# A change to a kernel

A Trainium2 kernel in raw Bass. Each change is traced through the code before it is run; then its result is given, and at the end why.

## The inputs

From the reference program:

~~~python
kernel_name = 'mk_seq_preln_d1_jaxref_r8_be3f04'
_drawn_inputs = setup_inputs
def setup_inputs(seed: int=0):
    np.random.seed(seed)
    _w = jnp.asarray
    def _L0_attn_setup():
        import jax, jax.numpy as jnp
        import numpy as np
        D_INNER, DT_RANK, D_STATE = (256, 64, 16)
        B_SZ, L = (2, 128)
        key = jax.random.key(seed)
        ks = jax.random.split(key, 4)
        x = jax.random.normal(ks[0], (B_SZ, L, D_INNER), dtype=jnp.float32)
        W_xproj = jax.random.normal(ks[1], (DT_RANK + 2 * D_STATE, D_INNER), dtype=jnp.float32) * (1.0 / np.sqrt(D_INNER))
        W_dt = jax.random.normal(ks[2], (D_INNER, DT_RANK), dtype=jnp.float32) * (1.0 / np.sqrt(DT_RANK))
        b_dt = jax.random.normal(ks[3], (D_INNER,), dtype=jnp.float32) * 0.01
        A_log = jnp.log(jnp.broadcast_to(jnp.arange(1, D_STATE + 1, dtype=jnp.float32), (D_INNER, D_STATE)))
        D = jnp.ones((D_INNER,), dtype=jnp.float32)
        return {'x': x, 'W_xproj': W_xproj, 'W_dt': W_dt, 'b_dt': b_dt, 'A_log': A_log, 'D': D}
    _L0_attn_in = _L0_attn_setup()
    def _L0_ffn_setup():
        import jax, jax.numpy as jnp
        import numpy as np
        B, S, D_IN, D_OUT, E = (4, 128, 256, 256, 32)
        MASK_DENSITY = 0.3
        THRESH = 0.5
        key = jax.random.key(seed)
        k_x, k_w, k_m, k_r = jax.random.split(key, 4)
        x = jax.random.normal(k_x, (B, S, D_IN), dtype=jnp.float32)
        bound = np.sqrt(1.0 / D_IN) * np.sqrt(3.0)
        weight = jax.random.uniform(k_w, (D_OUT, D_IN), minval=-bound, maxval=bound, dtype=jnp.float32)
        scale = jnp.ones((D_OUT,), dtype=jnp.float32)
        expert_masks = (jax.random.uniform(k_m, (E, D_OUT, D_IN)) < MASK_DENSITY).astype(jnp.float32)
        router_w = 0.01 * jax.random.normal(k_r, (E, D_IN), dtype=jnp.float32)
        return {'x': x, 'weight': weight, 'scale': scale, 'expert_masks': expert_masks, 'router_w': router_w}
    _L0_ffn_in = _L0_ffn_setup()
    _d = {'L0_attn_x': _L0_attn_in['x'], 'L0_attn_W_xproj': _L0_attn_in['W_xproj'], 'L0_attn_W_dt': _L0_attn_in['W_dt'], 'L0_attn_b_dt': _L0_attn_in['b_dt'], 'L0_attn_A_log': _L0_attn_in['A_log'], 'L0_attn_D': _L0_attn_in['D'], 'L0_ffn_weight': _L0_ffn_in['weight'], 'L0_ffn_scale': _L0_ffn_in['scale'], 'L0_ffn_expert_masks': _L0_ffn_in['expert_masks'], 'L0_ffn_router_w': _L0_ffn_in['router_w']}
    _x0 = _d['L0_attn_x']
    _d['L0_attn_x'] = jax.random.normal(jax.random.fold_in(jax.random.key(seed), 1), (2, 1024, 256), dtype=_x0.dtype)
    del _x0
    return _d
def setup_inputs(seed=0):
    import zlib
    import numpy as np
    out = dict(_drawn_inputs(seed))
    spreads = {'L0_attn_D': (1.0, 0.2), 'L0_ffn_scale': (1.0, 0.2)}
    factors = {'L0_attn_b_dt': 8.0}
    for name, (base, spread) in spreads.items():
        noise = np.random.default_rng([zlib.crc32(name.encode()), seed]).standard_normal(out[name].shape)
        drawn = base * np.exp(spread * noise) if base else spread * noise
        out[name] = jnp.asarray(drawn.astype(out[name].dtype))
    for name, factor in factors.items():
        out[name] = (out[name] * factor).astype(out[name].dtype)
    return out
~~~

## The kernel

This version passes the check below. Parts that the changes do not touch are left out, as marked.

~~~python
import concourse.bass as bass
from concourse import mybir
from contextlib import ExitStack
P = 128
B, L, D = 2, 1024, 256
R, N = 64, 16
E = 32
T = B * L
TB = T // P
LB = L // P
DH = D // P
HC = 512
LH = L // HC
M = 64
TILES = 64
SLOTS = TILES * M
BLOCKS = SLOTS // P
# ... lines 18 to 24 stand in the diff
    i32 = mybir.dt.int32
    ALU, ACT, AX = mybir.AluOpType, mybir.ActivationFunctionType, mybir.AxisListType
    xs = nc.dram_tensor("sorted_tokens", (SLOTS, 2 * D), fp16, kind="Internal").ap()
    ys = nc.dram_tensor("sorted_outputs", (SLOTS, D), fp32, kind="Internal").ap()
    ctx = ExitStack()
    with ctx:
        def sb(name, shape, dt=fp32):
            return ctx.enter_context(nc.sbuf_tensor(name, shape, dt))
        def sem(name):
            return ctx.enter_context(nc.semaphore(name))
        cst = sb("cst", [P, C_END])
        ident = cst[:, C_ID:C_ID + P]
# ... lines 37 to 39 left out
        pick = sb("pick", [96, E], bf16)
        x_sb = sb("x_sb", [P, TB, D])
        xn = sb("xn", [P, TB, D])
        xnT = sb("xnT", [P, DH, T])
        delta = sb("delta", [P, DH, T])
        u = sb("u", [P, DH, T])
# ... lines 46 to 52 stand in the diff
        scale_bc = sb("scale_bc", [P, D])
        wxT = sb("wxT", [P, DH, 96])
        wdT = sb("wdT", [R, D])
        rwT = sb("rwT", [P, DH, E])
        wqT = sb("wqT", [P, DH, D])
        diag_d = sb("diag_d", [P, DH, P])
        bc3 = sb("bc3", [96, T], bf16)
        st = sb("st", [P, TB, 6])
        mv = sb("mv", [P, TB, 2])
        ve = sb("ve", [P, TB])
        lnv = sb("lnv", [P, TB])
        r0 = sb("r0", [P, TB])
        rr = sb("rr", [P, TB])
        rt = sb("rt", [P, TB])
        rstd = sb("rstd", [P, TB])
        dA = sb("dA", [P, 2, DH, L])
        bx = sb("bx", [P, DH, L])
        h = sb("h", [P, 2, DH, L])
        prod = sb("prod", [P, 2, DH, L])
        cb = sb("cb", [P, 2, L])
        mask_sb = sb("mask_sb", [P, 4, DH, D])
        wT = sb("wT", [P, E, DH, D], fp16)
        flat = "p a h l -> p (a h l)"
        before = prod[:, :, :, :].rearrange(flat)
# ... lines 77 to 79 left out
        rw_nat = before[0:E, 1280:1280 + D]
        wd_nat = before[:, 1536:1536 + DH * R].rearrange("p (h r) -> p h r", h=DH)
        early = mask_sb[:, :, :, :].rearrange(flat)
        bc_rest = early[:, 0:HC]
        bc_mid = early[:, HC:HC + HC // 2].bitcast(bf16)
        bc_low = early[:, HC + HC // 2:2 * HC].bitcast(bf16)
        capped = early[:, 2 * HC:4 * HC].rearrange("p (s c) -> p s c", s=2)
# ... lines 87 to 93 stand in the diff
        xsT = bx[:, :, :].bitcast(fp16).rearrange("p h (b q t) -> p h b q t", q=4, t=P)[:, :, 0:2, :, :]
# ... lines 95 to 114 stand in the diff
        yacc = bank[:, 0:4, :].rearrange("p (h c) n -> p h (c n)", h=DH)
        b_ps = bank[:, 4:6, :].rearrange("p c n -> p (c n)")
        c_ps = bank[:, 6, :]
        w_ps = bank[:, 7, :]
# ... lines 119 to 127 left out
        s_wsb = sem("weights_evacuated")
        s_amul = sem("a_exp_ready")
        s_a = sem("a_ready")
        s_ve = sem("variance_ready")
        s_lnv = sem("log_variance_ready")
        s_r0 = sem("rstd_guess")
        s_xn = sem("xn_ready")
# ... lines 135 to 144 stand in the diff
        s_delta = sem("delta_ready")
        s_u = sem("u_ready")
        s_diag = sem("diag_ready")
        s_dve = sem("dve_step")
        s_bready = sem("b_ready")
        s_cready = sem("c_ready")
        s_cevac = sem("c_evacuated")
# ... lines 152 to 159 left out
        s_yps = sem("y_transposed")
        s_x1 = sem("x1_ready")
        s_xn2 = sem("xn2_ready")
        s_hi = sem("high_parts_ready")
# ... lines 164 to 169 stand in the diff
        s_oh = sem("onehot_ready")
        s_rank = sem("ranks_ready")
        s_pos = sem("positions_ready")
        s_te = sem("tile_experts_ready")
# ... lines 174 to 180 left out
        s_gath = [sem(f"gathered{q}") for q in range(4)]
        s_res = sem("result_ready")
        s_out = sem("result_stored")
# ... lines 184 to 190 stand in the diff
        def _(sp):
            for q in range(4):
                sp.dma_start(x_sb[:, 4 * q:4 * q + 4, :], x_v[:, q // 2, 4 * (q % 2):4 * (q % 2) + 4, :]).then_inc(s_x[q], 16)
# ... lines 194 to 200 left out
            sp.dma_start(xs.rearrange("(t p) c -> p t c", p=P),
                         zero[:, :].unsqueeze(1).to_broadcast([P, BLOCKS, 2 * D])).then_inc(s_zeroed, 16)
            def load_mask(e, j):
                sp.dma_start(mask_sb[:, j, :, :], masks[bass.ds(e, 1), :, :].rearrange("e (h p) i -> p (e h) i", p=P)
                             ).then_inc(s_mask[j], 16)
            sp.wait_ge(s_delta, B * DH * LH)
            sp.wait_ge(s_bc3, B * LH)
            for j in range(4):
                load_mask(j, j)
            with sp.Fori(1, E // 4) as i:
# ... lines 211 to 214 left out
            sp.wait_ge(s_scat, 16 * TB)
# ... lines 216 to 219 left out
            for q in range(Q4):
                sp.wait_ge(s_res, 4 * q + 4)
                sp.dma_start(out_v[:, q // 2, 4 * (q % 2):4 * (q % 2) + 4, :], res[:, 4 * q:4 * q + 4, :]).then_inc(s_out, 16)
            sp.wait_ge(s_out, 16 * Q4)
        @block.gpsimd
        def _(pool):
            pool.memset(zero[:, :], 0.0).then_inc(s_zero, 1)
            def products(k, j, head=False):
                pool.wait_ge(s_cevac, k * 2 + 2)
                for dh in range(DH):
                    pool.wait_ge(s_scan, k * 2 + (dh + 1))
                    if not head:
                        pool.wait_ge(s_sum, k * 2 + (dh - 3))
                    pool.tensor_tensor(prod[:, j, dh, :], h[:, j, dh, :], cb[:, j, :], ALU.mult).then_inc(s_prod, 1)
            for j in range(2):
                products(j, j, head=True)
            with pool.Fori(1, B * N // 2) as i:
                for j in range(2):
                    products(i * 2 + j, j)
            for q in range(Q4):
                pool.wait_ge(s_hi, q + 1)
                pool.tensor_tensor(hl[:, 4 * q:4 * q + 4, D:2 * D], xn[:, 4 * q:4 * q + 4, :],
                                   hl[:, 4 * q:4 * q + 4, 0:D], ALU.subtract).then_inc(s_lo, 1)
            pool.wait_ge(s_zeroed, 16)
            pool.wait_ge(s_lo, Q4)
            pool.wait_ge(s_pos, 1)
            for t in range(TB):
                pool.indirect_dma_start(xs, bass.IndirectOffsetOnAxis(ap=pos[:, t:t + 1], axis=0),
                                        hl[:, t, :], None).then_inc(s_scat, 16)
            for j in range(2):
                pool.wait_ge(s_ys[j], 16 * (QUADS // 2))
            for t in range(TB):
                pool.indirect_dma_start(ytok[:, t, :], None, ys,
                                        bass.IndirectOffsetOnAxis(ap=pos[:, t:t + 1], axis=0)).then_inc(s_gath[t // 4], 16)
        @block.scalar
        def _(act):
            act.dma_start(cst[:, :], consts).then_inc(s_early, 16)
            act.dma_start(wx_nat[:, :], w_xproj).then_inc(s_early, 16)
            act.dma_start(wd_nat[:, :, :], w_dt.rearrange("(h p) r -> p h r", p=P)).then_inc(s_early, 16)
            act.dma_start(bdt[:, :], b_dt.rearrange("(h p) -> p h", p=P),
# ... lines 260 to 264 left out
            wd_ps, wx_ps, rw_ps = bank[0:R, 6, 0:D], bank[:, 6, D:D + DH * 96], bank[:, 6, HC - DH * E:HC]
            act.wait_ge(s_wps, 1)
            act.activation(wxT[:, :, :], wx_ps.rearrange("p (h k) -> p h k", h=DH), ACT.Copy).then_inc(s_wsb, 1)
            act.activation(wdT[:, :], wd_ps, ACT.Copy).then_inc(s_wsb, 1)
# ... lines 269 to 273 left out
            def xnT_out(b, q, src):
                act.wait_ge(s_xnps, DH * LH * b + q + 1)
                dh, c = q % DH, q // DH
# ... lines 277 to 283 stand in the diff
                act.activation(capped[:, s, :], capped[:, s, :], ACT.Exp).then_inc(s_exp, 1)
                act.wait_ge(s_exp, n)
                act.activation(capped[:, s, :], capped[:, s, :], ACT.Ln, bias=1.0).then_inc(s_soft, 1)
            rstd_guess(1, slice(0, LB))
            for q in range(DH * LH):
                xnT_out(0, q, bank[:, q, :])
# ... lines 290 to 296 stand in the diff
            act.activation(wqT[:, :, :], bank[:, 7, :].rearrange("p (h o) -> p h o", h=DH), ACT.Copy).then_inc(s_wsb, 1)
            act.activation(ident16[:, :], ident, ACT.Copy).then_inc(s_cast, 1)
            act.activation(tri_bf[:, :], cst[:, C_TRI:C_TRI + P], ACT.Copy).then_inc(s_cast, 1)
            act.activation(ones_bf[:, :], cst[:, C_ONE:C_ONE + P], ACT.Copy).then_inc(s_cast, 1)
            act.wait_ge(s_a, 1)
            act.wait_ge(s_delta, DH * LH)
            def c_rows(k, j, head=False):
                if not head:
                    act.wait_ge(s_prod, k * 2 - 2)
                for c in range(LH):
                    act.wait_ge(s_cready, k * 2 + (c + 1))
                    act.activation(cb[:, j, c * HC:(c + 1) * HC], c_ps, ACT.Copy).then_inc(s_cevac, 1)
            def decays(b, n, k, j, head=False):
                for dh in range(DH):
                    if not head:
                        act.wait_ge(s_scan, k * 2 + (dh - 3))
                    act.activation(dA[:, j, dh, :], delta[:, dh, b * L:(b + 1) * L], ACT.Exp,
                                   scale=a_neg[:, dh, bass.ds(n, 1)]).then_inc(s_da, 1)
            def y_out(b):
# ... lines 316 to 333 stand in the diff
                    c_rows(i * 2 + j, j)
            act.wait_ge(s_delta, B * DH * LH)
# ... lines 336 to 348 stand in the diff
                act.wait_ge(s_xn2, 4 * q + 4)
                act.activation(hl[:, 4 * q:4 * q + 4, 0:D], xn[:, 4 * q:4 * q + 4, :], ACT.Copy).then_inc(s_hi, 1)
# ... lines 351 to 356 stand in the diff
            def quad_out(q, j, head=False):
                act.wait_ge(s_tps, q + 1)
                if not head:
                    act.wait_ge(s_mm, q - 1)
                act.activation(xsT[:, j, :, :, :].rearrange("p b q t -> p (b q t)"), bank[:, j, :].bitcast(fp16),
                               ACT.Copy).then_inc(s_tsb, 1)
            def store(q, j):
                act.wait_ge(s_ysb, q + 1)
                act.dma_start(ys_v[bass.ds(q, 1)].rearrange("q p t d -> p (q t) d"), ys_sb[:, j, :, :]).then_inc(s_ys[j], 16)
            quad_out(0, 0, head=True)
            quad_out(1, 1, head=True)
            with act.Fori(1, QUADS // 2) as i:
# ... lines 369 to 371 left out
            for q in range(QUADS - 2, QUADS):
                store(q, q % 2)
        @block.vector
        def _(dve):
            step = [0]
            def then_next(ins):
                step[0] += 1
                ins.then_inc(s_dve, 1)
                dve.wait_ge(s_dve, step[0])
            def norm_stats(blocks):
                for t in range(blocks.start, blocks.stop):
                    if x_wait and t % 4 == 0:
                        dve.wait_ge(s_x[t // 4], 16)
                    last = dve.bn_stats(st[:, t, :], x_sb[:, t, :])
                then_next(last)
                for t in range(blocks.start, blocks.stop):
                    last = dve.bn_aggr(mv[:, t, :], st[:, t, :])
                then_next(last)
                dve.tensor_scalar(ve[:, blocks], mv[:, blocks, 1], EPS, None, ALU.add).then_inc(s_ve, 1)
            def norm_apply(n, blocks, done):
                dve.wait_ge(s_r0, n)
                then_next(dve.tensor_tensor(rr[:, blocks], r0[:, blocks], r0[:, blocks], ALU.mult))
                then_next(dve.tensor_tensor(rt[:, blocks], rr[:, blocks], ve[:, blocks], ALU.mult))
                then_next(dve.tensor_scalar(rr[:, blocks], rt[:, blocks], -0.5, 1.5, ALU.mult, ALU.add))
                then_next(dve.tensor_tensor(rstd[:, blocks], rr[:, blocks], r0[:, blocks], ALU.mult))
# ... lines 397 to 424 stand in the diff
            norm_stats(slice(0, LB))
            dve.wait_ge(s_early, 16 * EARLY)
            dve.wait_ge(s_amul, 1)
            dve.tensor_scalar(a_neg[:, :, :], a_exp[:, :, :], -1.0, None, ALU.mult).then_inc(s_a, 1)
            norm_apply(1, slice(0, LB), s_xn)
            then_next(dve.tensor_tensor(pick[:, :], ident[0:96, 0:32], ident[0:96, 32:64], ALU.add))
            dve.tensor_tensor(pick[:, :], pick[:, :], ident[0:96, 64:96], ALU.add).then_inc(s_diag, 1)
            dve.wait_ge(s_late, 16 * LATE)
            then_next(dve.tensor_scalar(w_neg[:, :, :], w_nat[:, :, :], -0.25, None, ALU.is_lt))
# ... lines 434 to 447 stand in the diff
                rows = slice(b * L, (b + 1) * L)
                dve.wait_ge(s_bready, k + 1)
                for dh in range(DH):
                    if not (head and j == 0):
                        dve.wait_ge(s_scan, k * 2 + (dh - 1))
                    dve.tensor_tensor(bx[:, dh, :], b_ps, u[:, dh, rows], ALU.mult).then_inc(s_bx, 1)
                for dh in range(DH):
                    dve.wait_ge(s_bx, k * 2 + (dh + 1))
                    dve.wait_ge(s_da, k * 2 + (dh + 1))
                    if not head:
                        dve.wait_ge(s_prod, k * 2 + (dh - 3))
                    dve.tensor_tensor_scan(h[:, j, dh, :], dA[:, j, dh, :], bx[:, dh, :], 0.0,
                                           ALU.mult, ALU.add).then_inc(s_scan, 1)
                    if between is not None:
                        expert_weight(between + dh)
            def expert_weight(e):
# ... lines 464 to 480 stand in the diff
            dve.wait_ge(s_u, B * DH * LH)
            dve.wait_ge(s_wsb, 4)
            with dve.Fori(0, N // 2) as i:
                for j in range(2):
                    scans(1, i * 2 + (N + j), j, between=i * 4 + 2 * j)
            x_wait = False
            for half in range(2):
                for g in range(2 * half, 2 * half + 2):
                    dve.wait_ge(s_yps, g + 1)
                    four = x_sb[:, 4 * g:4 * g + 4, :].rearrange("p t d -> p (t d)")
                    dve.tensor_tensor(four, bank[:, 2 * g:2 * g + 2, :].rearrange("p c n -> p (c n)"), four, ALU.add).then_inc(s_x1, 1)
                dve.wait_ge(s_x1, 2 * half + 2)
                norm_stats(slice(half * LB, (half + 1) * LB))
            for half in range(2):
                norm_apply(3 + half, slice(half * LB, (half + 1) * LB), s_xn2)
            logits = bank[:, 4, :].rearrange("p (t e) -> p t e", e=E)
            dve.wait_ge(s_logit, 1)
            then_next(dve.tensor_reduce(mx[:, :], logits, AX.X, ALU.max))
            dve.tensor_tensor(diff[:, :, :], logits, mx[:, :].unsqueeze(2).to_broadcast([P, TB, E]), ALU.subtract).then_inc(s_diff, 1)
            dve.wait_ge(s_diff, 1)
            from_end = cst[:, C_RE:C_RE + E].unsqueeze(1).to_broadcast([P, TB, E])
            then_next(dve.scalar_tensor_tensor(cand[:, :, :], diff[:, :, :], 0.0, from_end, ALU.is_equal, ALU.mult))
            then_next(dve.tensor_reduce(first[:, :], cand[:, :, :], AX.X, ALU.max))
            dve.tensor_tensor(oh[:, :, :], from_end, first[:, :].unsqueeze(2).to_broadcast([P, TB, E]), ALU.is_equal).then_inc(s_oh, 1)
            dve.wait_ge(s_ex, 1)
# ... lines 506 to 515 stand in the diff
                                               bank[:, 5, :].rearrange("p (t e) -> p t e", e=E), ALU.mult, ALU.add))
            then_next(dve.tensor_tensor(where[:, :, :], where[:, :, :], oh[:, :, :], ALU.mult))
            then_next(dve.tensor_reduce(pos_f[:, :], where[:, :, :], AX.X, ALU.add))
            dve.tensor_copy(pos[:, :], pos_f[:, :]).then_inc(s_pos, 1)
            then_next(dve.tensor_tensor(past[:, :, :], incl[:, :].unsqueeze(1).to_broadcast([P, TILES, E]),
                                        cst[:, C_TILE:C_TILE + TILES].unsqueeze(2).to_broadcast([P, TILES, E]), ALU.is_le))
            then_next(dve.tensor_reduce(te_f[:, :], past[:, :, :], AX.X, ALU.add))
            dve.tensor_scalar(te[:, :], te_f[:, :], float(E - 1), None, ALU.min).then_inc(s_te, 1)
            def scaled(q, j, stored=None):
# ... lines 525 to 527 left out
                dve.tensor_tensor(ys_sb[:, j, :, :], bank[0:M, 2 + 2 * j:4 + 2 * j, :].rearrange("p c (t d) -> p (c t) d", d=D),
                                  scale_bc[0:M, :].unsqueeze(1).to_broadcast([M, 4, D]), ALU.mult).then_inc(s_ysb, 1)
            for j in range(2):
                scaled(j, j)
            with dve.Fori(1, QUADS // 2) as i:
                for j in range(2):
                    scaled(i * 2 + j, j, stored=i * 16)
            for t in range(TB):
                if t % 4 == 0:
                    dve.wait_ge(s_gath[t // 4], 16 * 4)
                dve.scalar_tensor_tensor(res[:, t, :], ytok[:, t, :], top_w[:, t:t + 1], x_sb[:, t, :],
                                         ALU.mult, ALU.add).then_inc(s_res, 1)
        @block.tensor
        def _(pe):
            wd_ps, wx_ps, rw_ps = bank[0:R, 6, 0:D], bank[:, 6, D:D + DH * 96], bank[:, 6, HC - DH * E:HC]
            pe.wait_ge(s_early, 16 * EARLY)
            for dh in range(DH):
                pe.transpose(wx_ps[:, 96 * dh:96 * dh + 96], wx_nat[:, dh * P:(dh + 1) * P], ident[0:96, 0:96])
            for dh in range(DH):
                mm = pe.transpose(wd_ps[:, dh * P:(dh + 1) * P], wd_nat[:, dh, :], ident)
            mm.then_inc(s_wps, 1)
            def turn_xn(b, q, dst):
                dh, c = q % DH, q // DH
                for t in range(4):
                    blk = b * LB + 4 * c + t
                    pe.wait_ge(s_xn, blk + 1)
                    mm = pe.transpose(dst[:, t * P:(t + 1) * P], xn[:, blk, dh * P:(dh + 1) * P], ident)
                mm.then_inc(s_xnps, 1)
            def project(b, c, dst):
                cols = slice(b * L + c * HC, b * L + (c + 1) * HC)
                pe.wait_ge(s_xnsb, DH * LH * b + DH * (c + 1))
                for dh in range(DH):
                    mm = pe.matmul(dst[0:96, :], wxT[:, dh, :], xnT[:, dh, cols], start=(dh == 0), stop=(dh == DH - 1))
                mm.then_inc(s_xd, 1)
# ... lines 562 to 568 stand in the diff
            for c in range(LH):
                project(0, c, bank[:, 4 + c, :])
            pe.wait_ge(s_xnsb, DH * LH)
            for q in range(DH * LH):
                delta_in(0, q, bank[:, q, :])
            pe.wait_ge(s_wq, 1)
            for dh in range(DH):
                pe.transpose(rw_ps[:, E * dh:E * dh + E], rw_nat[:, dh * P:(dh + 1) * P], ident[0:E, 0:E])
            for ic in range(DH):
                for oc in range(DH):
# ... lines 579 to 623 stand in the diff
                    pe.wait_ge(s_wt, e)
                for ic in range(DH):
                    for oc in range(DH):
                        mm = pe.transpose(w_ps[:, ic * D + oc * P:ic * D + (oc + 1) * P],
                                          mask_sb[:, j, oc, ic * P:(ic + 1) * P], ident)
                mm.then_inc(s_mps, 1)
            def skip_term(b):
                for dh in range(DH):
                    for c in range(LH):
                        cols = slice(b * L + c * HC, b * L + (c + 1) * HC)
                        pe.matmul(yacc[:, dh, c * HC:(c + 1) * HC], diag_d[:, dh, :], xnT[:, dh, cols],
                                  start=True, stop=False, skip_group_check=True)
            def sums(k, j, dh, last=False):
                pe.wait_ge(s_prod, k * 2 + (dh + 1))
                for c in range(LH):
# ... lines 639 to 677 stand in the diff
            pe.wait_ge(s_yT, DH * B)
            for g in range(Q4):
                for t in range(4):
                    for dh in range(DH):
                        blk = 4 * g + t
# ... lines 683 to 688 stand in the diff
                        pe.wait_ge(s_x1, Q4)
                    if q >= 2:
                        pe.wait_ge(s_x2T, q - 1)
                    for t in range(4):
                        pe.wait_ge(s_xn2, 4 * q + t + 1)
                        for dh in range(DH):
                            mm = pe.transpose(bank[:, 2 * (q % 2) + dh, t * P:(t + 1) * P],
                                              xn[:, 4 * q + t, dh * P:(dh + 1) * P], ident)
# ... lines 697 to 707 stand in the diff
            for t in range(TB):
                pe.matmul(bank[:, 6, 0:E], ones_bf[:, :], oh[:, t, :], start=(t == 0), stop=(t == TB - 1))
            pe.matmul(bank[:, 5, :], tri_bf[:, :], oh_f, start=True, stop=False, skip_group_check=True)
            for s in range(1, TB):
                mm = pe.matmul(bank[:, 5, s * E:], ones_bf[:, :], oh_f[:, 0:(TB - s) * E], start=False,
                               stop=(s == TB - 1), skip_group_check=True)
            mm.then_inc(s_rank, 1)
            pe.wait_ge(s_te, 1)
            def turn(q, s, times, src, head=False):
                j = s % 2
                pe.wait_ge(s_xs[s // 2], times)
                if not head:
                    pe.wait_ge(s_tsb, q - 1)
                tps = bank[:, j, :].bitcast(fp16)
                for blk in range(2):
                    for part in range(4):
# ... lines 724 to 752 stand in the diff
    import numpy as np
    c = np.zeros((P, C_END), np.float32)
    c[:, C_ID:C_ID + P] = np.eye(P)
# ... lines 756 to 762 stand in the diff
    import numpy as _np
    import concourse.bacc as _bacc
    from concourse import mybir as _mybir
# ... lines 766 to 772 left out
    args.append(nc.dram_tensor("out_0_dram", (B, L, D), _mybir.dt.float32, kind="ExternalOutput").ap())
# ... lines 774 to 776 left out
~~~

## The check

Each version is built for the chip and then run in the instruction-level simulator with its race detector on. The run must end, and the outputs must be finite and agree with the reference within bounds. A version can fail by a data race, a semaphore race, a deadlock, NaN or inf, wrong values, a read of memory that it has not written, or a refusal by the build. The simulator fills memory that was never written with NaN and refuses most reads of bytes that still belong to an earlier tile.

## Change 1, to the kernel above

~~~diff
--- before.py
+++ after.py
@@ -18,7 +18,7 @@
 QUADS = TILES // 4
 LOADS = QUADS // 2
 EPS = 1e-5
-C_ID, C_TRI, C_ONE, C_RE, C_CNT, C_TILE, C_END = 0, 128, 256, 384, 416, 448, 512
+C_ID, C_TRI, C_ONE, C_RE, C_TILE, C_END = 0, 128, 256, 384, 416, 480
 def selective_scan_then_routed_ternary_ffn(nc, x, w_xproj, w_dt, b_dt, a_log, d_skip,
                                            weight, scale, masks, router_w, consts, out):
     fp32, fp16, bf16 = mybir.dt.float32, mybir.dt.float16, mybir.dt.bfloat16
@@ -46,7 +46,8 @@
         yT = xn[:, :, :].rearrange("p t d -> p (t d)").rearrange("p (h l) -> p h l", h=DH)
         bdt = sb("bdt", [P, DH])
         dsk = sb("dsk", [P, DH])
-        low = sb("low", [R, L])
+        xd = sb("xd", [96, L])
+        zb = sb("zb", [P, 2, HC])
         alog = sb("alog", [P, DH, N])
         a_exp = sb("a_exp", [P, DH, N])
         a_neg = sb("a_neg", [P, DH, N])
@@ -87,7 +88,6 @@
         after = dA[:, :, :, :].rearrange(flat)
         diff, ex, cand, where = (after[:, n * TB * E:(n + 1) * TB * E].rearrange("p (t e) -> p t e", t=TB)
                                  for n in range(4))
-        over = after[:, 4 * TB * E:4 * TB * E + E * (T // M)].rearrange("p (e k) -> p e k", e=E)
         past = mask_sb[:, :, :, :].rearrange(flat).rearrange("p (t e) -> p t e", e=E)
         xs_sb = [v[:, :, :, :].rearrange(flat).bitcast(fp16).rearrange("p (g t c) -> p g t c", g=LOADS // 2, t=4)
                  for v in (h, prod)]
@@ -95,20 +95,20 @@
         ys_sb = cb[0:M, :, :].rearrange("p j (t d) -> p j t d", d=D)
         hl = delta[:, :, :].bitcast(fp16).rearrange("p h (t c) -> p (h t) c", c=2 * D)
         xn2T = u
+        logitsT = after[0:E, 4 * TB * E:4 * TB * E + T]
         ytok = xnT[:, :, :].rearrange("p h (t c) -> p (h t) c", c=D)
         res = yT[:, :, :].rearrange("p h (t c) -> p (h t) c", c=D)
         mx = sb("mx", [P, TB])
         se = sb("se", [P, TB])
+        spare = bx[:, 1, L // 2:L]
         top_w = sb("top_w", [P, TB])
         first = sb("first", [P, TB])
-        oh = sb("oh", [P, TB, E], bf16)
-        cnt = sb("cnt", [P, E])
-        ntile = sb("ntile", [P, E])
-        incl = sb("incl", [P, E])
-        base = sb("base", [P, E])
+        oh = spare[:, 0:TB * E // 2].bitcast(bf16).rearrange("p (t e) -> p t e", t=TB)
+        cnt, cnt_t, ntile, incl, base = (spare[:, TB * E // 2 + n * E:TB * E // 2 + (n + 1) * E] for n in range(5))
+        cnt, cnt_t = cnt.bitcast(i32), cnt_t.bitcast(i32)
         pos_f = sb("pos_f", [P, TB])
         pos = sb("pos", [P, TB], i32)
-        te_f = sb("te_f", [P, TILES])
+        te_f = bx[:, 0, L // 2:L // 2 + TILES]
         te = sb("te", [P, TILES], i32)
         zero = sb("zero", [P, 2 * D], fp16)
         bank = ctx.enter_context(nc.psum_tensor("bank", [P, 8, HC], fp32))
@@ -135,10 +135,10 @@
         s_xnps = sem("xn_transposed")
         s_xnsb = sem("xnT_ready")
         s_xd = sem("projected")
-        s_low = sem("low_ready")
-        s_rest = sem("bc_rest_ready")
+        s_low = sem("xd_ready")
         s_bc3 = sem("bc3_ready")
         s_z = sem("z_ready")
+        s_zb = sem("z_with_bias_ready")
         s_cap = sem("capped_ready")
         s_exp = sem("softplus_exp_ready")
         s_soft = sem("log1p_ready")
@@ -164,6 +164,8 @@
         s_lo = sem("low_parts_ready")
         s_x2ps = sem("xn2_transposed")
         s_x2T = sem("xn2T_ready")
+        s_lps = sem("logits_by_expert_ready")
+        s_lsb = sem("logits_by_expert_evacuated")
         s_logit = sem("logits_ready")
         s_diff = sem("diff_ready")
         s_ex = sem("exp_ready")
@@ -184,7 +186,7 @@
         x_v = x.rearrange("b (t p) d -> p b t d", p=P)
         out_v = out.rearrange("b (t p) d -> p b t d", p=P)
         EARLY, LATE = 5, 4
-        PEELED = 6
+        PEELED = 8
         Q4 = TB // 4
         block = ctx.enter_context(nc.Block())
         @block.sync
@@ -277,7 +279,16 @@
                 act.activation(xnT[:, dh, b * L + c * HC:b * L + (c + 1) * HC], src, ACT.Copy).then_inc(s_xnsb, 1)
             def low_out(b, c, src):
                 act.wait_ge(s_xd, LH * b + c + 1)
-                act.activation(low[:, c * HC:(c + 1) * HC], src[0:R, :], ACT.Copy).then_inc(s_low, 1)
+                if b:
+                    act.wait_ge(s_z, DH * LH)
+                    act.wait_ge(s_bc3, LH)
+                act.activation(xd[:, c * HC:(c + 1) * HC], src[0:96, :], ACT.Copy).then_inc(s_low, 1)
+            def z_out(b, q, src):
+                n = DH * LH * b + q
+                act.wait_ge(s_z, n + 1)
+                if n >= 2:
+                    act.wait_ge(s_delta, n - 1)
+                act.activation(zb[:, q % 2, :], src, ACT.Identity, bias=bdt[:, q % DH:q % DH + 1]).then_inc(s_zb, 1)
             def log_part(b, q):
                 s, n = q % 2, DH * LH * b + q + 1
                 act.wait_ge(s_cap, n)
@@ -290,7 +301,10 @@
             for c in range(LH):
                 low_out(0, c, bank[:, 4 + c, :])
             for q in range(DH * LH):
-                log_part(0, q)
+                z_out(0, q, bank[:, q, :])
+                if q:
+                    log_part(0, q - 1)
+            log_part(0, DH * LH - 1)
             rstd_guess(2, slice(LB, TB))
             act.wait_ge(s_wps, 2)
             act.activation(rwT[:, :, :], rw_ps.rearrange("p (h e) -> p h e", h=DH), ACT.Copy).then_inc(s_wsb, 1)
@@ -316,18 +330,22 @@
                 act.wait_ge(s_sum, DH * N * (b + 1))
                 for dh in range(DH):
                     act.activation(yT[:, dh, b * L:(b + 1) * L], yacc[:, dh, :], ACT.Copy).then_inc(s_yT, 1)
-            def prepare(m):
-                if m < 4:
-                    xnT_out(1, m, w_ps)
-                elif m < 6:
-                    low_out(1, m - 4, w_ps)
-                elif m < 10:
-                    log_part(1, m - 6)
+            def prepare(k):
+                if k < 2:
+                    for q in range(2 * k, 2 * k + 2):
+                        xnT_out(1, q, w_ps)
+                elif k < 4:
+                    low_out(1, k - 2, w_ps)
+                else:
+                    for q in range(2) if k < 6 else range(2, 4):
+                        if k % 2 == 0:
+                            z_out(1, q, w_ps)
+                        else:
+                            log_part(1, q)
             for k in range(PEELED):
                 decays(0, k, k, k % 2, head=(k < 2))
                 c_rows(k, k % 2, head=(k < 2))
-                prepare(2 * k)
-                prepare(2 * k + 1)
+                prepare(k)
             with act.Fori(PEELED // 2, N // 2) as i:
                 for j in range(2):
                     decays(0, i * 2 + j, i * 2 + j, j)
@@ -336,13 +354,15 @@
             for j in range(2):
                 decays(1, j, N + j, j)
                 c_rows(N + j, j)
-                if j == 0:
-                    y_out(0)
+            y_out(0)
             with act.Fori(1, N // 2) as i:
                 for j in range(2):
                     decays(1, i * 2 + j, i * 2 + (N + j), j)
                     c_rows(i * 2 + (N + j), j)
             y_out(1)
+            def logits_out(q):
+                act.wait_ge(s_lps, q + 1)
+                act.activation(logitsT[:, q * HC:(q + 1) * HC], bank[0:E, 6 + q % 2, :], ACT.Copy).then_inc(s_lsb, 1)
             rstd_guess(3, slice(0, LB))
             rstd_guess(4, slice(LB, TB))
             for q in range(Q4):
@@ -351,6 +371,9 @@
                 act.wait_ge(s_x2ps, q + 1)
                 act.activation(xn2T[:, :, q * HC:(q + 1) * HC],
                                bank[:, 2 * (q % 2):2 * (q % 2) + 2, :], ACT.Copy).then_inc(s_x2T, 1)
+                if q:
+                    logits_out(q - 1)
+            logits_out(Q4 - 1)
             act.wait_ge(s_diff, 1)
             act.activation(ex[:, :, :], diff[:, :, :], ACT.Exp).then_inc(s_ex, 1)
             ys_v = ys.rearrange("(q t p) d -> q p t d", t=4, p=M)
@@ -397,28 +420,27 @@
                 for t in range(blocks.start, blocks.stop):
                     dve.tensor_scalar(xn[:, t, :], x_sb[:, t, :], mv[:, t, 0:1], rstd[:, t:t + 1],
                                       ALU.subtract, ALU.mult).then_inc(done, 1)
-            def bc_parts(b, c, src):
-                lanes, cols = slice(R, 96), slice(b * L + c * HC, b * L + (c + 1) * HC)
-                dve.wait_ge(s_xd, LH * b + c + 1)
-                then_next(dve.tensor_copy(bc3[lanes, cols], src[lanes, :]))
-                dve.tensor_tensor(bc_rest[lanes, :], src[lanes, :], bc3[lanes, cols], ALU.subtract).then_inc(s_rest, 1)
-                dve.wait_ge(s_rest, LH * b + c + 1)
+            def bc_parts(b, c):
+                lanes, part, cols = slice(R, 96), slice(c * HC, (c + 1) * HC), slice(b * L + c * HC, b * L + (c + 1) * HC)
+                dve.wait_ge(s_low, LH * b + c + 1)
+                then_next(dve.tensor_copy(bc3[lanes, cols], xd[lanes, part]))
+                then_next(dve.tensor_tensor(bc_rest[lanes, :], xd[lanes, part], bc3[lanes, cols], ALU.subtract))
                 then_next(dve.tensor_copy(bc_mid[lanes, :], bc_rest[lanes, :]))
                 then_next(dve.tensor_tensor(bc_low[lanes, :], bc_rest[lanes, :], bc_mid[lanes, :], ALU.subtract))
                 then_next(dve.tensor_copy(bc3[0:32, cols], bc_mid[lanes, :]))
                 dve.tensor_copy(bc3[32:64, cols], bc_low[lanes, :]).then_inc(s_bc3, 1)
                 dve.wait_ge(s_bc3, LH * b + c + 1)
-            def cap(b, q, src):
-                dve.wait_ge(s_z, DH * LH * b + q + 1)
-                if DH * LH * b + q >= 2:
-                    dve.wait_ge(s_delta, DH * LH * b + q - 1)
-                dve.tensor_scalar(capped[:, q % 2, :], src, bdt[:, q % DH:q % DH + 1], 30.0, ALU.add, ALU.min).then_inc(s_cap, 1)
-            def delta_u(b, q, src):
+            def cap(b, q):
+                n = DH * LH * b + q
+                dve.wait_ge(s_zb, n + 1)
+                if n >= 2:
+                    dve.wait_ge(s_delta, n - 1)
+                dve.tensor_scalar(capped[:, q % 2, :], zb[:, q % 2, :], 30.0, None, ALU.min).then_inc(s_cap, 1)
+            def delta_u(b, q):
                 dh, c = q % DH, q // DH
                 n, cols = DH * LH * b + q + 1, slice(b * L + c * HC, b * L + (c + 1) * HC)
                 dve.wait_ge(s_soft, n)
-                dve.scalar_tensor_tensor(delta[:, dh, cols], src, bdt[:, dh:dh + 1], capped[:, q % 2, :],
-                                         ALU.add, ALU.max).then_inc(s_delta, 1)
+                dve.tensor_tensor(delta[:, dh, cols], zb[:, q % 2, :], capped[:, q % 2, :], ALU.max).then_inc(s_delta, 1)
                 dve.wait_ge(s_delta, n)
                 dve.tensor_tensor(u[:, dh, cols], delta[:, dh, cols], xnT[:, dh, cols], ALU.mult).then_inc(s_u, 1)
             x_wait = True
@@ -434,14 +456,13 @@
             dve.scalar_tensor_tensor(w_nat[:, :, :], w_nat[:, :, :], 0.25, w_neg[:, :, :], ALU.is_gt, ALU.subtract).then_inc(s_wq, 1)
             for dh in range(DH):
                 dve.tensor_scalar(diag_d[:, dh, :], ident, dsk[:, dh:dh + 1], None, ALU.mult).then_inc(s_diag, 1)
-            for c in range(LH):
-                bc_parts(0, c, bank[:, 4 + c, :])
-            for q in range(2):
-                cap(0, q, bank[:, q, :])
             for q in range(DH * LH):
-                delta_u(0, q, bank[:, q, :])
-                if q < 2:
-                    cap(0, q + 2, bank[:, q + 2, :])
+                cap(0, q)
+                if q < LH:
+                    bc_parts(0, q)
+                if q:
+                    delta_u(0, q - 1)
+            delta_u(0, DH * LH - 1)
             norm_stats(slice(LB, TB))
             norm_apply(2, slice(LB, TB), s_xn)
             def scans(b, k, j, head=False, between=None):
@@ -464,17 +485,19 @@
                 dve.wait_ge(s_mps, e + 1)
                 dve.tensor_tensor(wT[:, bass.ds(e, 1), :, :].rearrange("p e h o -> p (e h o)"), w_ps,
                                   wqT[:, :, :].rearrange("p h o -> p (h o)"), ALU.mult).then_inc(s_wt, 1)
-            def prepare(m):
-                if 4 <= m < 6:
-                    bc_parts(1, m - 4, w_ps)
-                elif 6 <= m < 10:
-                    cap(1, m - 6, w_ps)
-                    delta_u(1, m - 6, w_ps)
+            def prepare(k):
+                if 2 <= k < 4:
+                    bc_parts(1, k - 2)
+                if k >= 4:
+                    for q in range(2) if k < 6 else range(2, 4):
+                        if k % 2 == 0:
+                            cap(1, q)
+                        else:
+                            delta_u(1, q)
             dve.wait_ge(s_u, DH * LH)
             for k in range(PEELED):
                 scans(0, k, k % 2, head=(k < 2))
-                prepare(2 * k)
-                prepare(2 * k + 1)
+                prepare(k)
             with dve.Fori(PEELED // 2, N // 2) as i:
                 for j in range(2):
                     scans(0, i * 2 + j, j)
@@ -506,10 +529,9 @@
             then_next(dve.tensor_reduce(se[:, :], ex[:, :, :], AX.X, ALU.add))
             dve.reciprocal(top_w[:, :], se[:, :])
             dve.wait_ge(s_rank, 1)
-            then_next(dve.tensor_copy(cnt[:, :], bank[:, 6, 0:E]))
-            then_next(dve.tensor_tensor(over[:, :, :], cnt[:, :].unsqueeze(2).to_broadcast([P, E, T // M]),
-                                        cst[:, C_CNT:C_CNT + T // M].unsqueeze(1).to_broadcast([P, E, T // M]), ALU.is_gt))
-            then_next(dve.tensor_reduce(ntile[:, :], over[:, :, :], AX.X, ALU.add))
+            then_next(dve.tensor_scalar(cnt[:, :], bank[:, 6, 0:E], float(M - 1), None, ALU.add))
+            then_next(dve.tensor_scalar(cnt_t[:, :], cnt[:, :], M.bit_length() - 1, None, ALU.arith_shift_right))
+            then_next(dve.tensor_copy(ntile[:, :], cnt_t[:, :]))
             then_next(dve.tensor_tensor_scan(incl[:, :], cst[:, C_ONE:C_ONE + E], ntile[:, :], 0.0, ALU.mult, ALU.add))
             then_next(dve.tensor_tensor(base[:, :], incl[:, :], ntile[:, :], ALU.subtract))
             then_next(dve.scalar_tensor_tensor(where[:, :, :], base[:, :].unsqueeze(1).to_broadcast([P, TB, E]), float(M),
@@ -562,7 +584,7 @@
             def delta_in(b, q, dst):
                 dh, c = q % DH, q // DH
                 pe.wait_ge(s_low, LH * b + c + 1)
-                pe.matmul(dst, wdT[:, dh * P:(dh + 1) * P], low[:, c * HC:(c + 1) * HC], start=True, stop=True).then_inc(s_z, 1)
+                pe.matmul(dst, wdT[:, dh * P:(dh + 1) * P], xd[0:R, c * HC:(c + 1) * HC], start=True, stop=True).then_inc(s_z, 1)
             for q in range(DH * LH):
                 turn_xn(0, q, bank[:, q, :])
             pe.wait_ge(s_wsb, 2)
@@ -579,45 +601,46 @@
                     mm = pe.transpose(bank[:, 7, ic * D + oc * P:ic * D + (oc + 1) * P],
                                       w_nat[:, oc, ic * P:(ic + 1) * P], ident)
             mm.then_inc(s_wps, 1)
-            def prepare(m):
-                if m < 4:
+            def prepare(k, half):
+                m = 2 * k + half
+                if k < 2:
                     if m:
                         pe.wait_ge(s_xnsb, DH * LH + m)
                     else:
                         pe.wait_ge(s_wsb, 4)
                     turn_xn(1, m, w_ps)
-                elif m < 6:
+                elif k < 4 and half == 0:
                     pe.wait_ge(s_xnsb, 2 * DH * LH)
-                    if m == 5:
+                    if k == 3:
                         pe.wait_ge(s_low, LH + 1)
-                        pe.wait_ge(s_rest, LH + 1)
-                    project(1, m - 4, w_ps)
-                elif m < 10:
-                    if m == 6:
-                        pe.wait_ge(s_rest, 2 * LH)
+                    project(1, k - 2, w_ps)
+                elif k in (4, 6):
+                    q = (k - 4) + half
+                    if q == 0:
+                        pe.wait_ge(s_low, 2 * LH)
                     else:
-                        pe.wait_ge(s_delta, DH * LH + m - 6)
-                    delta_in(1, m - 6, w_ps)
+                        pe.wait_ge(s_zb, DH * LH + q)
+                    delta_in(1, q, w_ps)
             pe.wait_ge(s_diag, 1 + DH)
             pe.wait_ge(s_bc3, LH)
-            pe.wait_ge(s_delta, DH * LH)
+            pe.wait_ge(s_zb, DH * LH)
             pe.wait_ge(s_low, LH)
-            def rows_out(b, n, k, head=False):
+            def b_rows(b, n, k, head=False):
                 if not head:
                     pe.wait_ge(s_bx, k * 2)
-                pick_b = pick[:, bass.ds(n, 1)].to_broadcast([96, P])
-                pick_c = pick[:, bass.ds(n + N, 1)].to_broadcast([96, P])
                 for c in range(LH):
                     cols = slice(b * L + c * HC, b * L + (c + 1) * HC)
-                    mm = pe.matmul(b_ps[:, c * HC:(c + 1) * HC], pick_b, bc3[:, cols], start=True, stop=True)
+                    mm = pe.matmul(b_ps[:, c * HC:(c + 1) * HC], pick[:, bass.ds(n, 1)].to_broadcast([96, P]),
+                                   bc3[:, cols], start=True, stop=True)
                 mm.then_inc(s_bready, 1)
-                for c in range(LH):
-                    cols = slice(b * L + c * HC, b * L + (c + 1) * HC)
-                    if head and c == 0:
-                        pe.wait_ge(s_wsb, 4)
-                    else:
-                        pe.wait_ge(s_cevac, k * 2 + c)
-                    pe.matmul(c_ps, pick_c, bc3[:, cols], start=True, stop=True).then_inc(s_cready, 1)
+            def c_row(b, n, k, c, head=False):
+                cols = slice(b * L + c * HC, b * L + (c + 1) * HC)
+                if head and c == 0:
+                    pe.wait_ge(s_wsb, 4)
+                else:
+                    pe.wait_ge(s_cevac, k * 2 + c)
+                pe.matmul(c_ps, pick[:, bass.ds(n + N, 1)].to_broadcast([96, P]), bc3[:, cols],
+                          start=True, stop=True).then_inc(s_cready, 1)
             def turn_mask(e, j, times, head=False):
                 pe.wait_ge(s_mask[j], times)
                 if not head:
@@ -639,39 +662,38 @@
                     mm = pe.matmul(yacc[:, dh, c * HC:(c + 1) * HC], ident, prod[:, j, dh, c * HC:(c + 1) * HC],
                                    start=False, stop=last, skip_group_check=True)
                 mm.then_inc(s_sum, 1)
-            rows_out(0, 0, 0, head=True)
             skip_term(0)
-            prepare(0)
-            prepare(1)
-            for k in range(1, PEELED):
-                rows_out(0, k, k)
-                prepare(2 * k)
-                sums(k - 1, (k - 1) % 2, 0)
-                prepare(2 * k + 1)
-                sums(k - 1, (k - 1) % 2, 1)
+            for k in range(PEELED):
+                b_rows(0, k, k, head=(k == 0))
+                for c in range(LH):
+                    c_row(0, k, k, c, head=(k == 0))
+                    prepare(k, c)
+                    if k >= 2:
+                        sums(k - 2, k % 2, c)
             with pe.Fori(PEELED // 2, N // 2) as i:
                 for j in range(2):
-                    rows_out(0, i * 2 + j, i * 2 + j)
-                    for dh in range(DH):
-                        sums(i * 2 + (j - 1), 1 - j, dh)
-            rows_out(1, 0, N)
-            for dh in range(DH):
-                turn_mask(dh, dh, 16, head=(dh == 0))
-                sums(N - 1, 1, dh, last=True)
+                    b_rows(0, i * 2 + j, i * 2 + j)
+                    for c in range(LH):
+                        c_row(0, i * 2 + j, i * 2 + j, c)
+                        sums(i * 2 + (j - 2), j, c)
+            for k in range(2):
+                b_rows(1, k, N + k)
+                for c in range(LH):
+                    c_row(1, k, N + k, c)
+                    turn_mask(2 * k + c, 2 * k + c, 16, head=(2 * k + c == 0))
+                    sums(N + k - 2, k, c, last=(k == 1))
             pe.wait_ge(s_yT, DH)
             skip_term(1)
-            rows_out(1, 1, N + 1)
-            for dh in range(DH):
-                turn_mask(2 + dh, 2 + dh, 16)
-                sums(N, 0, dh)
             with pe.Fori(1, N // 2) as i:
                 for j in range(2):
-                    rows_out(1, i * 2 + j, i * 2 + (N + j))
-                    for dh in range(DH):
-                        turn_mask(i * 4 + (2 * j + dh), 2 * j + dh, i * 16 + 16)
-                        sums(i * 2 + (N + j - 1), 1 - j, dh)
-            for dh in range(DH):
-                sums(B * N - 1, 1, dh, last=True)
+                    b_rows(1, i * 2 + j, i * 2 + (N + j))
+                    for c in range(LH):
+                        c_row(1, i * 2 + j, i * 2 + (N + j), c)
+                        turn_mask(i * 4 + (2 * j + c), 2 * j + c, i * 16 + 16)
+                        sums(i * 2 + (N + j - 2), j, c)
+            for j in range(2):
+                for dh in range(DH):
+                    sums(B * N - 2 + j, j, dh, last=(j == 1))
             pe.wait_ge(s_bx, B * N * DH)
             pe.wait_ge(s_cevac, B * N * LH)
             pe.wait_ge(s_wt, E)
@@ -683,6 +705,11 @@
                         mm = pe.transpose(bank[:, 2 * g + t // 2, (t % 2) * D + dh * P:(t % 2) * D + (dh + 1) * P],
                                           yT[:, dh, blk * P:(blk + 1) * P], ident)
                 mm.then_inc(s_yps, 1)
+            def turn_logits(q):
+                pe.wait_ge(s_lsb, q + 1)
+                for t in range(4 * q, 4 * q + 4):
+                    mm = pe.transpose(bank[:, 4, t * E:(t + 1) * E], logitsT[:, t * P:(t + 1) * P], ident[0:E, 0:E])
+                return mm
             for q in range(Q4 + 1):
                 if q < Q4:
                     if q == 0:
@@ -697,11 +724,13 @@
                     mm.then_inc(s_x2ps, 1)
                 if q:
                     pe.wait_ge(s_x2T, q)
-                    for t in range(4 * q - 4, 4 * q):
-                        for dh in range(DH):
-                            mm = pe.matmul(bank[:, 4, t * E:(t + 1) * E], xn2T[:, dh, t * P:(t + 1) * P], rwT[:, dh, :],
-                                           start=(dh == 0), stop=(dh == DH - 1))
-            mm.then_inc(s_logit, 1)
+                    for dh in range(DH):
+                        mm = pe.matmul(bank[0:E, 6 + (q - 1) % 2, :], rwT[:, dh, :], xn2T[:, dh, (q - 1) * HC:q * HC],
+                                       start=(dh == 0), stop=(dh == DH - 1))
+                    mm.then_inc(s_lps, 1)
+                if q >= 2:
+                    turn_logits(q - 2)
+            turn_logits(Q4 - 1).then_inc(s_logit, 1)
             pe.wait_ge(s_oh, 1)
             pe.wait_ge(s_cast, 3)
             oh_f = oh[:, :, :].rearrange("p t e -> p (t e)")
@@ -724,29 +753,34 @@
                         at = (4 * blk + part) * P
                         mm = pe.transpose(tps[:, at:at + P], src[:, blk, part * P:(part + 1) * P], ident16[:, :])
                 mm.then_inc(s_tps, 1)
-            def multiply(q, j, head=False):
+            def experts_of(q):
+                _, experts = nc.values_load_multi_w_load_instructions(
+                    te[0:1, bass.ds(q * 4, 16)], engines=[mybir.EngineType.PE], min_val=0, max_val=E - 1)
+                return [experts[4 * s:4 * s + 4] for s in range(4)]
+            def multiply(q, j, experts, head=False):
                 pe.wait_ge(s_tsb, q + 1)
                 if not head:
                     pe.wait_ge(s_ysb, q - 1)
                 for tile in range(4):
-                    expert = pe.value_load(te[0:1, bass.ds(q * 4 + tile, 1)], min_val=0, max_val=E - 1)
                     for part in range(4):
                         mm = pe.matmul(bank[0:M, 2 + 2 * j + tile // 2, (tile % 2) * D:(tile % 2 + 1) * D],
                                        xsT[:, j, tile // 2, part, (tile % 2) * M:(tile % 2 + 1) * M],
-                                       wT[:, bass.ds(expert, 1), part % 2, :].rearrange("p e o -> p (e o)"),
+                                       wT[:, bass.ds(experts[tile], 1), part % 2, :].rearrange("p e o -> p (e o)"),
                                        start=(part == 0), stop=(part == 3))
                 mm.then_inc(s_mm, 1)
             def source(g, s):
                 return xs_sb[s // 2][:, bass.ds(g, 1), 2 * (s % 2):2 * (s % 2) + 2, :].rearrange("p g t c -> p (g t) c")
+            experts = experts_of(0)
             for s in range(4):
                 turn(s, s, 16, source(0, s), head=(s < 2))
                 if s:
-                    multiply(s - 1, (s - 1) % 2, head=(s < 3))
+                    multiply(s - 1, (s - 1) % 2, experts[s - 1], head=(s < 3))
             with pe.Fori(1, QUADS // 4) as i:
+                experts = experts_of(i * 4 - 1)
                 for s in range(4):
                     turn(i * 4 + s, s, i * 16 + 16, source(i, s))
-                    multiply(i * 4 + (s - 1), (s - 1) % 2)
-            multiply(QUADS - 1, 1)
+                    multiply(i * 4 + (s - 1), (s - 1) % 2, experts[s])
+            multiply(QUADS - 1, 1, experts_of(QUADS - 4)[3])
 _INS = ['L0_attn_x', 'L0_attn_W_xproj', 'L0_attn_W_dt', 'L0_attn_b_dt', 'L0_attn_A_log', 'L0_attn_D',
         'L0_ffn_weight', 'L0_ffn_scale', 'L0_ffn_expert_masks', 'L0_ffn_router_w']
 def _constants():
@@ -756,7 +790,6 @@
     c[:, C_TRI:C_TRI + P] = np.triu(np.ones((P, P)), 1)
     c[:, C_ONE:C_ONE + P] = 1.0
     c[:, C_RE:C_RE + E] = E - np.arange(E)
-    c[:, C_CNT:C_CNT + T // M] = M * np.arange(T // M)
     c[:, C_TILE:C_TILE + TILES] = np.arange(TILES)
     return c
 def kernel(**inputs):
~~~

### Trace

1. The hunks in order.
 - Constants: `C_CNT` goes, `C_TILE` moves to 416, `C_END` is 480.
 - SBUF: `low` becomes `xd` [96, L], and `zb` [P, 2, 512] is new. `over` goes. `logitsT` is in `dA`; `oh`, `cnt`, `cnt_t`, `ntile`, `incl`, `base` and `te_f` move into `bx`.
 - Semaphores: `s_rest` goes; `s_zb`, `s_lps`, `s_lsb` come. `PEELED` is 8.
 - ACT: `low_out` copies 96 rows, `z_out` is new, `prepare(k)` is recut, `y_out(0)` moves, `logits_out` is new.
 - DVE: `bc_parts`, `cap`, `delta_u` read SBUF; tile counts use a shift.
 - PE: `b_rows` and `c_row` split, `sums` lag two steps, logits go through banks 6/7 then 4, experts load sixteen at a time.

2. Space. The new total can be formed if omitted lines 37 to 39 are the three 256-byte casts (`ident16`, `tri_bf`, `ones_bf`) and the early weights alias `prod`. `cst` 1920, casts 768, `pick` 64; five 16384 buffers (`x_sb`, `xn`, `xnT`, `delta`, `u`) 81920; `bdt`, `dsk` 16; `xd` and `zb` 8192; three A tiles 384; `scale_bc` 1024; `wxT`, `wdT`, `rwT`, `wqT`, `diag_d` 768+1024+256+2048+1024 = 5120; `bc3` 4096. Subtotal 103504. Norm tiles 896; `dA`, `h`, `prod` 49152; `bx`, `cb`, `mask_sb` 24576; `wT` 32768; six small tiles 384; `te` 256; `zero` 1024. Total 212560. The Trainium skill's SBUF page gives about 208 KiB usable, so only a few hundred bytes remain. Rounding `bdt` and `dsk` up to 32 bytes costs 48. It fits narrowly; small builder constants are the residual risk.

3. Aliases in `bx`. `xsT` views 2048 fp16 per half as b=4 and keeps `0:2`, which is fp32 columns 0..511. `spare` is half 1, columns 512..1023: `oh` takes 256, five 32-column pieces take 160, ending at 416 of 512. `te_f` is half 0, columns 512..575. All are disjoint. The last scan's reads of `bx` reach DVE's `oh` write through `s_scan`, Pool, `s_prod`, PE, `s_sum`, ACT, `s_yT`, PE, `s_yps`. `logitsT` is `dA` columns 2048..4095, past `where`, ending exactly at 4096; the same chain orders it.

4. Does ACT read `bdt` before it lands? `z_out` uses `bias=bdt[...]` on ACT, formerly a DVE read. ACT waits `s_wps` 1, and PE raised that after `s_early` 80. The DMA line for `bdt` is fourth in the printed issue order, but its increment is left out. `EARLY` is 5 of nine loads; `cst`, `wx_nat`, `wd_nat` and the `alog` needed for `a_exp` account for four, so `bdt` fits as the fifth. No printed line contradicts that.

5. Prologue order. DVE: cap0, bc0, cap1, bc1, du0, cap2, du1, cap3, du2, du3. ACT: z0, z1, log0, z2, log1, z3, log2, log3. z2 waits `s_delta` 1, given by du0, which needs log0, which precedes z2. cap2 needs `s_zb` 3 from z2. z3 waits `s_delta` 2 from du1, which needs log1, before z3. No cycle. Slot `q%2` of `zb` and of `capped` is rewritten only after the delta two back.

6. PSUM hand-over. `skip_term(0)` overwrites banks 0..3, whose readers are now `z_out`; PE waits `s_zb` 4. `b_rows` overwrites banks 4 and 5, read by `low_out`; PE waits `s_low` 2. DVE no longer reads either group, so removal of `s_rest` leaves no unguarded reader.

7. Peeled trips with `w_ps`. At k=0, PE turns m=0, then `c_row(0,0,0,1)`, then m=1 waits `s_xnsb` 5; ACT reaches `xnT_out(1,0)` after `c_rows(0)`, whose second row PE already issued. At k=1 waits 6 and 7 follow likewise. At k=2, `s_xnsb` 8 comes from ACT's `prepare(1)`. At k=3, `s_low` 3 guards bank 7. `low_out(1,c)` overwrites `xd` after `s_z` 4 and `s_bc3` 2, so both readers are finished.

8. k=4: `s_low` 4, then q=1 waits `s_zb` 5; ACT's `z_out(1,0)` needs only `s_z` 5 and `s_delta` 3. k=5: `log_part` waits `s_cap` 5 and 6, raised in DVE's `prepare(4)`. k=6: `z_out(1,2)` waits `s_delta` 5 and `z_out(1,3)` waits 6, both from `prepare(5)`. PE waits `s_zb` 6, then 7. k=7 finishes `s_delta` 8 and `s_u` 8. Each wait has an earlier source.

9. Does a lag of two block Pool? `products(k)` waits `s_sum` 2k+dh-3, exactly sums(k-2, dh). PE issues these in trip k. Before sums(k-2, 1), `c_row` waits `s_cevac` 2k+1; ACT first needs `s_prod` 2k-2, the products of k-2, which need only sums through k-4. No cycle. In the middle loop i=5, j=0: k=10, `sums(8, 0, c)` waits `s_prod` 17 and 18, slot 0. Consistent.

10. Batch turn. k=16: `turn_mask(0)` overwrites bank 7; `s_mask[0]` follows SP's `s_delta` 8, hence after z_out(1,3). `turn_mask(1)` waits `s_wt` 1, from DVE after scan(16,0), which needs `s_prod` 29; sums(12) allow it. k=17: `sums(15, 1, c, last)` brings `s_sum` to 32. ACT's `y_out(0)` now follows `c_rows(17)`, whose two rows precede PE's `s_yT` wait. At i=7 the sums are 28 and 29; the tail does 30 and 31.

11. Logits. Output [32, 512] fits one bank. Bank 6 is reused at q=3 after `turn_logits(0)` waited `s_lsb` 1; bank 7 at q=4 after `s_lsb` 2. ACT's `logits_out(q-1)` follows `x2T(q)`, which PE's order allows. Old contents of banks 4, 6, 7 are covered by `s_x1` 4. `turn_logits` writes [128, 32] blocks of bank 4; transposes do not accumulate across blocks. The later count in bank 6 follows `s_lsb` 4.

12. Counts. (count+63)>>6 equals the old number of thresholds 64k below the count. The fp32 to int32 value is at most 2111, exact; the Trainium skill's DVE operand page says shifts act on raw bits, and both operands are int32. `then_next` orders each step.

13. Experts. Head `experts_of(0)` serves quads 0..2. Loop i loads from 16i-4, so `experts[s]` is quad 4i-1+s, matching `multiply(i * 4 + (s - 1), ...)`. i=3 reads 44..59; the tail reads 48..63 and takes group 3, quad 15. `s_te` precedes all. Sixteen registers at a time on PE depends on the builder's allocation, which is not shown.

14. Weighing: no cycle, missing order, or wrong index appears. The riskiest new access is `z_out` rewriting `zb` while DVE may still use it; `act.wait_ge(s_delta, n - 1)` closes it. Residual doubt lies in the narrow SBUF margin, the sixteen-register load and the unseen `bdt` increment. The forecast is a pass.

Verdict before the run: it passes the check (chance of passing: 80 in 100).

### Result

The version passed the check.

## Why change 1 passed

A near version deadlocked:

~~~text
DeadlockException: Deadlock detected!
simulate(): machine quiescent with 11 timeline(s) still parked — deadlock:
  Core 0: ACT waits for DVE, DVE waits for ACT.
  The program has branches, so an instruction said to be still to come may never run.
  Core 0: ACT is stuck at I-444 (Activation, kernel.py:291): delta_ready (Sem132) is 4 and must be >= 5. DVE I-970 (TensorTensor, kernel.py:443) would add 1, but DVE is stuck at it; 3 more instructions would add to it.
[cut]
~~~

From that version to this one:

~~~diff
--- before.py
+++ after.py
@@ -337,10 +337,10 @@
                 elif k < 4:
                     low_out(1, k - 2, w_ps)
-                elif k < 6:
-                    for q in range(2 * k - 8, 2 * k - 6):
-                        z_out(1, q, w_ps)
-                if 5 <= k < 7:
-                    for q in range(2 * k - 10, 2 * k - 8):
-                        log_part(1, q)
+                else:
+                    for q in range(2) if k < 6 else range(2, 4):
+                        if k % 2 == 0:
+                            z_out(1, q, w_ps)
+                        else:
+                            log_part(1, q)
             for k in range(PEELED):
                 decays(0, k, k, k % 2, head=(k < 2))
@@ -489,10 +489,10 @@
                 if 2 <= k < 4:
                     bc_parts(1, k - 2)
-                if 4 < k < 7:
-                    for q in range(2 * k - 10, 2 * k - 8):
-                        delta_u(1, q)
-                if 4 <= k < 6:
-                    for q in range(2 * k - 8, 2 * k - 6):
-                        cap(1, q)
+                if k >= 4:
+                    for q in range(2) if k < 6 else range(2, 4):
+                        if k % 2 == 0:
+                            cap(1, q)
+                        else:
+                            delta_u(1, q)
             dve.wait_ge(s_u, DH * LH)
             for k in range(PEELED):
@@ -615,10 +615,11 @@
                         pe.wait_ge(s_low, LH + 1)
                     project(1, k - 2, w_ps)
-                elif 4 <= k < 6:
-                    if m == 8:
+                elif k in (4, 6):
+                    q = (k - 4) + half
+                    if q == 0:
                         pe.wait_ge(s_low, 2 * LH)
                     else:
-                        pe.wait_ge(s_zb, DH * LH + m - 8)
-                    delta_in(1, m - 8, w_ps)
+                        pe.wait_ge(s_zb, DH * LH + q)
+                    delta_in(1, q, w_ps)
             pe.wait_ge(s_diag, 1 + DH)
             pe.wait_ge(s_bc3, LH)
~~~

The recut of batch 1's softplus could most easily have broken. `z_out` reuses slot `q % 2` of `zb` and first runs `act.wait_ge(s_delta, n - 1)`. ACT and DVE each follow program order, so that wait needs the delta of two slots earlier to be obtainable without later ACT work.

In the passing version ACT runs z0 and z1 at k=4, log0 and log1 at k=5, z2 and z3 at k=6, log2 and log3 at k=7. For q=2, n is 6 and the wait is `s_delta` 5. That comes from `delta_u(1, 0)`, which waits `s_soft` 5 from `log_part(1, 0)`, already issued at k=5.

The near version ran `z_out(1, q)` for q=2 and 3 at k=5, ahead of `log_part` for q=0 and 1. `z_out(1, 2)` then waited for delta 5, `delta_u(1, 0)` waited for softplus 5, and `log_part(1, 0)` stood behind `z_out` on ACT. The message shows this: `delta_ready` is 4 and must be >= 5, with DVE stuck at the TensorTensor that would add 1. The separating line is `if k % 2 == 0:` in ACT's `prepare`; DVE's `prepare` is aligned to the same phases. The rule comes from the code and the message.

On a chip. No chip run of this version is shown, and a pass in the simulator leaves that open.

The trace in hindsight. The forecast was right. Step 8 decided it: it derives `s_delta` 5 and 6 for the two `z_out` calls at k=6, "both from `prepare(5)`", the very dependency the near version broke; step 5 does the same for the prologue. Step 12 cites its page too widely: the page calls logical shifts exact in raw-bit mode, while the kernel uses `ALU.arith_shift_right`. Recounts agree, among them 212560 bytes, columns 416 of 512, and `s_sum` 2k+dh-3. Step 4 rests on the left-out `bdt` increment, step 2 on left-out lines 37 to 39, and step 13 on unseen register allocation. The pass settles the space, sixteen-register and `bdt` doubts for the build and the simulator only.

To carry over. When a two-slot software pipeline is regrouped into phases, check on each in-order engine that a wait guarding slot reuse does not stand ahead of the same engine's instruction that its release depends on.
